# A change to a kernel

A Trainium2 kernel in raw Bass. Each change is traced through the code before it is run; then its result is given, and at the end why.

## The inputs

From the reference program:

~~~python
kernel_name = 'mk_metaformer_d1_conv_nhwc128_321da1'
~~~

The reference program's inputs, by name, type and shape:

~~~text
x: float32 [16, 128, 128, 128]
L0_conv_wq: float32 [128, 128]
L0_conv_bq: float32 [128]
L0_conv_wk: float32 [128, 128]
L0_conv_bk: float32 [128]
L0_conv_wv: float32 [128, 128]
L0_conv_bv: float32 [128]
L0_conv_wo: float32 [128, 128]
L0_conv_bo: float32 [128]
L0_conv_gamma: float32 [128]
L0_conv_beta: float32 [128]
L0_ffn_gate_w: float32 [64, 128]
L0_ffn_gate_b: float32 [64]
L0_ffn_weight1: float32 [64, 129, 512]
L0_ffn_weight2: float32 [64, 513, 128]
~~~

## The kernel

This version passes the check below. Parts that the changes do not touch are left out, as marked.

~~~python
from contextlib import ExitStack
import concourse.bass as bass
from concourse import mybir
F32 = mybir.dt.float32
U32 = mybir.dt.uint32
ALU = mybir.AluOpType
ACT = mybir.ActivationFunctionType
AX = mybir.AxisListType.X
P = 128
W = 128
TI = 4
NI = P // TI
IC = 4
NK = NI // IC
TC = TI * IC
CW = TC * W
IW = TI * W
XR = 4
NO = 3
HEADS = 8
E = 64
K = 8
EPS_C, EPS_O, EPS_T = 1e-6, 1e-5, 1e-5
SI = 8
NS = NI // SI
# ... lines 26 to 44 stand in the diff
    out_v = out.rearrange("b c h w -> c b (h w)")
    rows_v = out.rearrange("b c h w -> (b c h) w")
    with ExitStack() as ctx:
        def sb(name, shape, dt=F32):
            return ctx.enter_context(nc.sbuf_tensor(name, shape, dt))
        def bank(name):
            return ctx.enter_context(nc.psum_tensor(name, [P, 512], F32))
        def sem(name):
            return ctx.enter_context(nc.semaphore(name))
# ... lines 54 to 91 stand in the diff
        pos = sb("pos", [P, 2 * NS * K])
        hot = sb("hot", [P, K, 2 * NS * K])
        tok8 = sb("tok8", [P, K]); e8 = sb("e8", [P, K]); eL = sb("eL", [P, 2, NS])
        sm = sb("sm", [P, 2 + 2 * NS])
        top8 = sb("top8", [P, K])
        TV = sb("TV", [P, NB * 4])
        TK = sb("TK", [P, NB * 4])
# ... lines 99 to 114 left out
        EQ = place(0, NB, 4, P)
        D = place(0, 2, 4, P)
        first = place(0, 2, 4, P)
        before = place(0, P)
        fold = place(0, E)
        FW = place(0, 2, 4, E)
# ... lines 121 to 131 left out
        V = place(1, 2, 4, W)
        CS = 4
        C = place(1, CS, 4, W)
        WR = 8
        wring = place(1, WR, 2 * HID)
# ... lines 137 to 153 stand in the diff
        s_rows = [sem(f"s_rows{i}") for i in range(4)]; s_sc = [sem(f"s_sc{i}") for i in range(CS)]
        s_w = [sem(f"s_w{i}") for i in range(WR)]
        tnames = ("rowf idx diag row eq fst nf idxs rbn rvar rln rr wv cen fw pmm p_done "
                  "bt btc h hb ht o ot xt v cmm c").split()
        R_ = {n: sem("r_" + n) for n in tnames}
        def val(b):
            c, it = b
            return c if it is None else it * 2 + c
        def cnt(b, per, extra):
            c, it = b
            base = c * per + extra
            return base if it is None else it * (2 * per) + base
        def item(b, t, lag, per=1):
            c, it = b
            off, i = divmod(t - lag, NI)
# ... lines 169 to 174 stand in the diff
            return n if it is None and rest == 0 and 0 <= n < NB else None
        def wait(eng, s, value):
            if not (isinstance(value, int) and value <= 0):
                eng.wait_ge(s, value)
        def dma_uses(b, extra=0):
            c, it = b
# ... lines 181 to 192 stand in the diff
        def utile(b, i, j):
            o = (i % IC) * IW + j * W
            return U[:, b[0] % 2, i // IC, o:o + W]
        def pair(ap, n):
            return ap[:, 2 * n * W:(2 * n + 2) * W].rearrange("p (h w) -> p w h", h=2)
        NCONST = 16 * 11
# ... lines 199 to 206 stand in the diff
            sp.dma_start(bet[:, :], beta.rearrange("(a n) -> a n", a=1).to_broadcast([P, W])).then_inc(s_const, 16)
            sp.dma_start(gwn[:, 0, :], gate_w).then_inc(s_const, 16)
            for g in range(2):
                sp.dma_start(gb2[g * E:(g + 1) * E, :], gate_b.rearrange("(e a) -> e a", a=1)).then_inc(s_const, 16)
            def body(b):
# ... lines 212 to 218 stand in the diff
                    if r := item(b, t, L_STORE, IC):
                        a, k = r
                        n = a[0] % 2 * NK + k
                        wait(sp, s_acc[n], dma_uses(a))
                        bv = val(a)
# ... lines 224 to 230 stand in the diff
            sp.dma_start(b1s, w1[:, W, :]).then_inc(s_bias, 16)
            sp.dma_start(b2s, w2[:, HID, :]).then_inc(s_bias, 16)
            def weights(e, n, s, first):
                if not first:
# ... lines 235 to 243 left out
            for q in range(CS):
                sp.wait_ge(s_sc[q], 64 * (NB // CS))
        @block.gpsimd
        def _(pool):
            gp = nc.gpsimd
# ... lines 249 to 254 stand in the diff
            hd = P // HEADS
            mv = mask[:, :].rearrange("p (h d) -> p h d", d=hd)
            gp.affine_select(out=mv, in_=mv, compare_op=ALU.is_ge, fill=-1e30, base=0,
                             pattern=[[-hd, HEADS], [0, hd]], channel_multiplier=1).then_inc(s_iota, 1)
            for g in range(2):
                pv = pick[:, g, :].rearrange("p (r e) -> p r e", r=2)
                gp.affine_select(out=pv, in_=pv, compare_op=ALU.not_equal, fill=1.0, base=-g * E,
                                 pattern=[[0, 2], [-1, E]], channel_multiplier=1).then_inc(s_iota, 1)
            pool.wait_ge(s_iota, 7)
            gp.affine_select(out=mv, in_=mv, compare_op=ALU.is_ge, fill=-1e30, base=hd - 1,
                             pattern=[[hd, HEADS], [0, hd]], channel_multiplier=-1).then_inc(s_iota, 1)
# ... lines 266 to 279 stand in the diff
                    gp.memset(before, 1.0).then_inc(s_prep, 1)
                    gp.memset(allone, 1.0).then_inc(s_prep, 1)
                    gp.iota(boff, pattern=[[HW, NB]], base=0, channel_multiplier=0,
                            allow_small_or_imprecise_dtypes=True).then_inc(s_prep, 1)
                    pool.wait_ge(s_prep, 3)
                    gp.affine_select(out=before, in_=before, compare_op=ALU.is_gt, fill=0.0,
                                     base=0, pattern=[[-1, P]], channel_multiplier=1).then_inc(s_prep, 1)
                pool.wait_ge(R_["idx"], n + 1)
                wait(pool, R_["rbn"], n - 3)
                for j in range(4):
                    gp.indirect_dma_start(out=R[:, n, j, :], out_offset=None, in_=rows_v,
                                          in_offset=bass.IndirectOffsetOnAxis(ap=idx[:, n, j:j + 1], axis=0),
# ... lines 292 to 323 stand in the diff
            for g in range(0, NB, CS):
                for j in range(4):
                    for n in range(g, g + CS):
                        q = n % CS
# ... lines 328 to 331 left out
                        gp.indirect_dma_start(out=rows_v,
                                              out_offset=bass.IndirectOffsetOnAxis(ap=idxs[:, n, j:j + 1], axis=0),
                                              in_=C[:, q, j, :], in_offset=None,
                                              bounds_check=NB * P * P - 1, oob_is_err=False,
                                              compute_op=ALU.add).then_inc(s_sc[q], 16)
        @block.scalar
# ... lines 338 to 343 stand in the diff
                        a, i = r
                        act.wait_ge(S["tru"], cnt(a, NI, i + 1))
                        wait(act, S["gram"], cnt(a, NI, i - 1))
                        sc.activation(UT[:, i % 2, :], T0[:, :], ACT.Copy).then_inc(S["ut_ready"], 1)
# ... lines 348 to 388 stand in the diff
                        act.wait_ge(S["seg_nm"], cnt(a, NS, s + 1))
                        sc.activation(LTS[:, s % 2, :], LTS[:, s % 2, :], ACT.Exp, bias=NM[:, a[0] % 2, s:s + 1],
                                      accum_out=CD[:, a[0] % 2, 2 * NS * K + s:2 * NS * K + s + 1]).then_inc(S["seg_exp"], 1)
                    if (r := item(b, t, S_ATT, NI)):
                        a, _ = r
# ... lines 394 to 396 left out
                    if (r := item(b, t, S_TEXP, NI)):
                        a, _ = r
# ... lines 399 to 415 left out
            for n in range(NB):
                act.wait_ge(R_["cmm"], n + 1)
                wait(act, s_sc[n % CS], n // CS * 64)
                sc.activation(C[:, n % CS, :, :].rearrange("p j w -> p (j w)"), O[n % 2][:, :], ACT.Copy).then_inc(R_["c"], 1)
        @block.tensor
        def _(pe):
# ... lines 422 to 443 stand in the diff
                        pe.wait_ge(S["ut_ready"], cnt(a, NI, i + 1))
                        if i == 0:
# ... lines 446 to 459 stand in the diff
                        pe.wait_ge(S["seg_exp"], cnt(a, NS, NS))
                        c, it = a
                        pe.wait_ge(S["mt_ready"], cnt(a, 1, 2 if it is not None else min(2, NB - c)))
                        n = 2 * NS * K + NS
# ... lines 464 to 478 stand in the diff
                        pe.wait_ge(S["a1s"], cnt(a, 1, 1))
                        te.matmul(MB[:, 0:P], wT[:, 0, :], A1s[:, :], start=True, stop=False)
                        te.matmul(MB[:, 0:P], bqk[:, 0, :], hbk[:, :], start=False, stop=True).then_inc(S["att"], 1)
                    if (r := item(b, t, S_WP, NI)):
                        a, _ = r
                        pe.wait_ge(S["p_ready"], cnt(a, 1, 1))
                        te.matmul(MB[:, 0:P], At[:, :], wT[:, 2, :], start=True, stop=True).then_inc(S["wp"], 1)
# ... lines 486 to 529 stand in the diff
                        te.matmul((G, O[2])[n % 2][:, :], allone, D[:, n % 2, :, :].rearrange("p j w -> p (j w)"),
                                  start=True, stop=True).then_inc(R_["row"], 1)
                    if (n := late(b, t, S_POOL + 1)) is not None:
                        pe.wait_ge(R_["fw"], n + 1)
                        wait(pe, R_["p_done"], n - 1)
                        for j in range(4):
                            last = te.matmul(O[n % 2][:, 0:E], R[:, n, j, :], FW[:, n % 2, j, :], start=(j == 0), stop=(j == 3))
# ... lines 537 to 545 left out
            def hidden(n, s, uses):
                pe.wait_ge(s_w[s], uses)
                for c in range(HC):
                    last = te.matmul((G, O[2])[s % 2][:, c * NB:(c + 1) * NB], wring[:, s, c * P:(c + 1) * P],
                                     PT[:, bass.ds(n, 1), :], start=True, stop=True)
                last.then_inc(R_["h"], 1)
            def output(n, s):
                pe.wait_ge(R_["ht"], n + 1)
                wait(pe, R_["ot"], n - 1)
                for c in range(HC):
                    last = te.matmul((T0, T1)[s % 2][:, 0:NB], wring[:, s, HID + c * P:HID + (c + 1) * P],
# ... lines 557 to 571 left out
            for n in range(NB):
# ... lines 573 to 577 left out
                for j in range(4):
                    last = te.matmul(O[n % 2][:, j * P:(j + 1) * P], EQ[:, n, j, :], V[:, n % 2, j, :], start=True, stop=True)
                last.then_inc(R_["cmm"], 1)
        @block.vector
        def _(dve):
# ... lines 583 to 589 left out
            link(ve.tensor_scalar(hbk[:, :], bqk[:, 1, :], float(HW), None, ALU.mult))
            link(ve.tensor_reduce(gws[:, 0:1], gwn[:, 0, :], AX, ALU.add))
            link(ve.tensor_scalar(gws[:, 1:2], gws[:, 0:1], 1.0 / W, None, ALU.mult))
            ve.tensor_scalar(gwn[:, 1, :], gwn[:, 0, :], gws[:, 1:2], None, ALU.subtract).then_inc(s_setup, 1)
# ... lines 594 to 623 stand in the diff
                        n = 2 * NS * K + NS
                        mv = MB[:, 0:2 * n].rearrange("p (g n) -> p g n", g=2)
                        ve.tensor_copy(XV[:, :, :], mv[:, :, 0:NS * K])
                        ve.tensor_copy(XT[:, :, :], mv[:, :, NS * K:2 * NS * K])
                        ve.tensor_copy(XS[:, :, :], mv[:, :, 2 * NS * K:n]).then_inc(S["crossed"], 1)
# ... lines 629 to 636 left out
                        dve.wait_ge(S["t1"], cnt(a, 4, 2))
                        ve.tensor_copy(tpf[:, :], tp[:, :]).then_inc(S["t1"], 1)
                        dve.wait_ge(S["t1"], cnt(a, 4, 3))
# ... lines 640 to 650 stand in the diff
                        ve.tensor_copy(A1s[:, :], MB[:, 0:P]).then_inc(S["a1s"], 1)
                    if (r := item(b, t, S_ATT, NI)):
                        a, _ = r
                        dve.wait_ge(S["att"], cnt(a, 1, 1))
                        ve.scalar_tensor_tensor(At[:, :], MB[:, 0:P], SCALE, mask[:, :], ALU.mult, ALU.add).then_inc(S["att_s"], 1)
                        dve.wait_ge(S["att_s"], cnt(a, 1, 1))
                        ve.tensor_reduce(mx[:, 0:1], At[:, :], AX, ALU.max, negate=True).then_inc(S["nmx"], 1)
                    if (r := item(b, t, S_ATT + 1, NI)):
                        a, _ = r
# ... lines 660 to 662 left out
                        ve.tensor_scalar(At[:, :], At[:, :], mx[:, 2:3], None, ALU.mult).then_inc(S["p_ready"], 1)
                    if (r := item(b, t, S_WP, NI)):
                        a, _ = r
                        dve.wait_ge(S["wp"], cnt(a, 1, 1))
                        ve.tensor_copy(WPs[:, :], MB[:, 0:P]).then_inc(S["wps"], 1)
                    if (r := item(b, t, S_MT, NI)):
# ... lines 669 to 681 stand in the diff
                        if i % IC == 0:
# ... lines 683 to 719 stand in the diff
                        ve.max(CD[:, q, s * K:(s + 1) * K], LTS[:, s % 2, :]).then_inc(S["seg_v"], 1)
                    if (r := item(b, t, L_MAXI, SI)):
                        a, s = r
# ... lines 723 to 725 left out
                        ve.max_index(CI[:, q, s * K:(s + 1) * K], CD[:, q, s * K:(s + 1) * K], LTS[:, s % 2, :]).then_inc(S["seg_i"], 1)
                        ve.tensor_scalar(NM[:, q, s:s + 1], CD[:, q, s * K:s * K + 1], -1.0, None, ALU.mult).then_inc(S["seg_nm"], 1)
                    if (r := item(b, t, S_CAND, NI)):
                        a, _ = r
# ... lines 730 to 740 stand in the diff
                        M = 2 * NS * K
                        dve.wait_ge(S["t1"], cnt(a, 4, 4))
                        xt = XT[:, :, :].rearrange("p g n -> p (g n)").unsqueeze(1).to_broadcast([P, K, M])
                        ve.tensor_tensor(hot[:, :, :], hot[:, :, :], xt, ALU.mult).then_inc(S["t2"], 1)
                        dve.wait_ge(S["t2"], cnt(a, 5, 1))
                        ve.tensor_reduce(tok8[:, :], hot[:, :, :], AX, ALU.add).then_inc(S["t2"], 1)
                    if (r := item(b, t, S_FIN, NI)):
                        a, _ = r
# ... lines 749 to 756 left out
                        bv = val(a)
                        for g in range(2):
                            h = slice(g * E, (g + 1) * E)
                            ve.tensor_scalar(TV[h, bass.ds(bv * 4, 4)], e8[h, g * 4:g * 4 + 4], sm[h, 1:2], None, ALU.mult)
                            last = ve.tensor_copy(TK[h, bass.ds(bv * 4, 4)], tok8[h, g * 4:g * 4 + 4])
# ... lines 762 to 770 left out
                    if (n := late(b, t, S_POOL)) is not None:
# ... lines 772 to 775 left out
                        for m in range(2):
                            last = ve.bn_stats(stR[:, q, 2 * m:2 * m + 2, :].rearrange("p n s -> p (n s)"),
# ... lines 778 to 784 left out
                        ve.tensor_tensor(wvb[:, q, :], TV[:, n * 4:n * 4 + 4], rR[:, q, :], ALU.mult).then_inc(R_["wv"], 1)
# ... lines 786 to 848 left out
~~~

## The check

Each version is built for the chip and then run in the instruction-level simulator with its race detector on. The run must end, and the outputs must be finite and agree with the reference within bounds. A version can fail by a data race, a semaphore race, a deadlock, NaN or inf, wrong values, a read of memory that it has not written, or a refusal by the build. The simulator fills memory that was never written with NaN and refuses most reads of bytes that still belong to an earlier tile.

## Change 1, to the kernel above

~~~diff
--- before.py
+++ after.py
@@ -26,19 +26,18 @@
 SW = SI * TI // 2 * P
 HID = 512
 HC = HID // P
-L_LOAD, L_BNA, L_STA, L_U, L_TRU, L_UT, L_GRAM = 0, 6, 10, 11, 17, 18, 19
-S_MUT, S_G, S_A1, S_ATT, S_WP, S_MT = 49, 51, 52, 53, 55, 56
-L_MY, L_BNO, L_N, L_GB = 57, 58, 59, 60
-L_BNZ, L_STZ, L_STORE = 67, 71, 66
-L_TRZ, L_ZT, L_LOG, L_SC, L_TR2, L_LTE = 70, 71, 72, 73, 73, 74
-L_MAX, L_MAXI, L_EXP = 82, 86, 87
-S_CAND, S_CROSS, S_TOP, S_TEXP, S_FIN = 111, 112, 112, 114, 115
+L_LOAD, L_BNA, L_RA, L_NMU, L_U, L_TRU, L_UT, L_GRAM = 0, 6, 10, 11, 12, 14, 15, 16
+S_G, S_A1, S_ATT, S_WP, S_MT = 48, 50, 51, 53, 54
+L_MY, L_BNO, L_RO, L_Y, L_BETA, L_ACC = 55, 56, 57, 59, 60, 64
+L_BNZ, L_STORE, L_RZ, L_ZN = 67, 67, 71, 72
+L_TRZ, L_ZT, L_LOG, L_LTE = 73, 74, 75, 76
+L_MAX, L_MAXI, L_EXP = 85, 87, 88
+S_CAND, S_CROSS, S_TOP, S_TEXP, S_FIN = 112, 113, 114, 115, 116
 S_GATH, S_POOL, STEP = 70, 72, 1
 def program(nc, x, wq, bq, wk, bk, wv, wo, gamma, beta, gate_w, gate_b, w1, w2, out):
     NB = x.shape[0]
     HW = x.shape[2] * x.shape[3]
     SCALE = float(HW) ** -0.5
-    LOOP0, LOOPS = 4, (NB - 4) // 2
     LAST = NB + 3
     assert LAST * NI > S_FIN + (NB - 1) * NI and LAST * NI > NB * NI + S_POOL + STEP * (NB - 1)
     x_v = x.rearrange("b c h w -> c b (h w)")
@@ -54,38 +53,38 @@
         U = sb("U", [P, 2, NK, CW])
         xa = sb("xa", [P, XR, CW])
         UT = sb("UT", [P, 2, IW])
-        zT = sb("zT", [P, 2, IW])
-        Ls = sb("Ls", [P, 2, TI * E])
+        zT = sb("zT", [P, 3, IW])
+        zn = sb("zn", [P, 2, IW])
         LTS = sb("LTS", [P, 2, SW])
         ident = sb("ident", [P, P])
         pick = sb("pick", [P, 2, P])
         gam = sb("gam", [P, W])
         bet = sb("bet", [P, W])
         mask = sb("mask", [P, P])
-        nat = sb("nat", [P, 4, P])
+        wvn = sb("wvn", [P, P])
         wT = sb("wT", [P, 3, P])
         bqk = sb("bqk", [1, 2, P])
         hbk = sb("hbk", [1, P])
         gwn = LTS[0:E, 0, 0:2 * W].rearrange("p (n w) -> p n w", n=2)
+        nat = LTS[:, 1, 0:3 * P].rearrange("p (n f) -> p n f", n=3)
         gws = sb("gws", [E, 2])
         gwT = sb("gwT", [P, E])
         gb2 = sb("gb2", [P, 1])
         stA = sb("stA", [P, 2, TC, 3])
-        vA = sb("vA", [P, TC]); sA = sb("sA", [P, TC]); rA = sb("rA", [P, 2, TC])
-        MU = sb("MU", [P, 2, P])
-        MUT = sb("MUT", [P, 2, P])
-        Gs = sb("Gs", [P, P]); A1s = sb("A1s", [P, P]); At = sb("At", [P, P])
-        WPs = sb("WPs", [P, P])
+        sA = sb("sA", [P, TC]); rA = sb("rA", [P, 2, TC]); nA = sb("nA", [P, 2, TC])
+        eps = sb("eps", [P, 3])
+        Gs = sb("Gs", [P, P]); A1s = sb("A1s", [P, P])
+        At, WPs = Gs, A1s
         mx = sb("mx", [P, 3])
         MT = sb("MT", [P, 2, P])
-        stO = sb("stO", [P, 2, TI, 3])
-        vO = sb("vO", [P, 2, TI]); sO = sb("sO", [P, 2, TI]); rO = sb("rO", [P, 2, TI]); mO = sb("mO", [P, 2, TI])
+        stO = sb("stO", [P, 2, 2 * TI, 3])
+        sO = sb("sO", [P, 2 * TI]); rO = sb("rO", [P, 2, 2 * TI])
         stZ = sb("stZ", [P, 2, TC, 3])
-        vZ = sb("vZ", [P, TC]); sZ = sb("sZ", [P, TC]); rZ = sb("rZ", [P, 2, TC])
+        sZ = sb("sZ", [P, TC]); rZ = sb("rZ", [P, 2, TC])
         CD = sb("CD", [P, 2, 2 * NS * K + NS])
         CI = sb("CI", [P, 2, NS * K], U32)
         NM = sb("NM", [P, 2, NS])
-        ci = sb("ci", [P, 2, NS * K], U32)
+        ci = sb("ci", [P, 3, NS * K], U32)
         soff = sb("soff", [P, NS * K])
         XV = sb("XV", [P, 2, NS * K]); XT = sb("XT", [P, 2, NS * K]); XS = sb("XS", [P, 2, NS])
         tv = sb("tv", [P, K]); tp = sb("tp", [P, K], U32); tpf = sb("tpf", [P, K]); ng = sb("ng", [P, 1])
@@ -137,17 +136,16 @@
         R = xa[:, :, :].rearrange("p a (b j w) -> p (a b) j w", j=4, w=W)
         w1v = w1.rearrange("e d h -> d e h")
         w2v = w2[:, 0:HID, :].rearrange("e (c p) o -> p e c o", p=P)
-        T0, T1, G, LM, LT = (bank(n) for n in ("T0", "T1", "G", "LM", "LT"))
+        T0, T1, G, MB, LT = (bank(n) for n in ("T0", "T1", "G", "MB", "LT"))
         O = [bank(f"O{i}") for i in range(NO)]
-        L, MB = LM[:, 0:TI * E], LM[:, TI * E:512]
-        s_const = sem("s_const"); s_iota = sem("s_iota"); s_setup = sem("s_setup"); s_wtp = sem("s_wtp"); s_wtc = sem("s_wtc")
+        s_const = sem("s_const"); s_iota = sem("s_iota"); s_eps = sem("s_eps"); s_setup = sem("s_setup"); s_wtp = sem("s_wtp"); s_wtc = sem("s_wtc")
         s_x = [sem(f"s_x{i}") for i in range(XR)]
         s_acc = [sem(f"s_acc{i}") for i in range(2 * NK)]
         s_store = [sem(f"s_store{i}") for i in range(2 * NK)]
         s_setup_dve = sem("s_setup_dve")
-        names = ("a_bn a_var a_ln a_rstd a_mu u_ready tru ut_ready gram mut muts g g_copied a1 a1s att att_s "
-                 "nmx pexp prs p_ready wp wps mt mt_ready my o_bn o_var o_ln o_r o_rs n_done pool_g gb "
-                 "z_bn z_var z_ln z_r trz zt_ready lg l_scaled tr2 lt_done seg_v seg_i seg_nm seg_exp "
+        names = ("a_bn a_ln a_rstd a_nmu u_ready tru ut_ready gram g_copied a1 a1s att att_s "
+                 "nmx pexp prs p_ready wp wps mt mt_ready my o_bn o_ln o_r scaled y gb "
+                 "z_bn z_ln z_r zn trz zt_ready lg lt_done seg_v seg_i seg_nm seg_exp "
                  "tick c1 cand cross crossed t1 t2 texp fin").split()
         S = {n: sem("s_" + n) for n in names}
         s_tail = sem("s_tail"); s_prep = sem("s_prep"); s_bias = sem("s_bias")
@@ -169,6 +167,9 @@
             if it is None and not 0 <= c + off < NB:
                 return None
             return ((c + off, it), i // per) if i % per == 0 else None
+        def pair_of(b, t, lag):
+            r = item(b, t, lag)
+            return (r[0], r[1] // 2) if r and r[1] % 2 == 1 else None
         def late(b, t, start):
             c, it = b
             n, rest = divmod((c - NB) * NI + t - start, STEP)
@@ -181,12 +182,7 @@
             base = 16 * (c // 2 + 1 + extra)
             return base if it is None else it * 16 + base
         def bodies(eng, body):
-            for c in range(LOOP0):
-                body((c, None))
-            with eng.Fori(0, LOOPS) as it:
-                body((LOOP0, it))
-                body((LOOP0 + 1, it))
-            for c in range(NB, LAST):
+            for c in range(LAST):
                 body((c, None))
         def chunk(b, k):
             return U[:, b[0] % 2, k, :]
@@ -199,8 +195,9 @@
         block = ctx.enter_context(nc.Block())
         @block.sync
         def _(sp):
-            for i, w in enumerate((wq, wk, wv, wo)):
+            for i, w in enumerate((wq, wk, wo)):
                 sp.dma_start(nat[:, i, :], w).then_inc(s_const, 16)
+            sp.dma_start(wvn[:, :], wv).then_inc(s_const, 16)
             sp.dma_start(bqk[:, 0, :], bq.rearrange("(a n) -> a n", a=1)).then_inc(s_const, 16)
             sp.dma_start(bqk[:, 1, :], bk.rearrange("(a n) -> a n", a=1)).then_inc(s_const, 16)
             sp.dma_start(gam[:, :], gamma.rearrange("(a n) -> a n", a=1).to_broadcast([P, W])).then_inc(s_const, 16)
@@ -212,7 +209,7 @@
                 for t in range(NI):
                     if r := item(b, t, L_LOAD, IC):
                         a, k = r
-                        wait(sp, S["u_ready"], cnt(a, NK, k - XR + 1))
+                        wait(sp, S["u_ready"], cnt(a, NI, IC * (k - XR + 1)))
                         bv = val(a)
                         sp.dma_start(xa[:, k % XR:k % XR + 1, :],
                                      x_v[:, bass.ds(bv, 1), k * CW:(k + 1) * CW]).then_inc(s_x[k % XR], 16)
@@ -224,7 +221,7 @@
                         sp.dma_start(out_v[:, bass.ds(bv, 1), k * CW:(k + 1) * CW],
                                      U[:, a[0] % 2, k:k + 1, :]).then_inc(s_store[n], 16)
             bodies(sp, body)
-            sp.wait_ge(S["trz"], NB * NI)
+            sp.wait_ge(S["zn"], NB * NI)
             for n in range(2 * NK):
                 sp.wait_ge(s_store[n], 16 * (NB // 2))
             sp.sem_inc(s_tail, 1)
@@ -249,6 +246,8 @@
             gp.memset(ident[:, :], 0.0).then_inc(s_iota, 1)
             gp.memset(mask[:, :], 0.0).then_inc(s_iota, 1)
             gp.memset(pick[:, :, :], 0.0).then_inc(s_iota, 1)
+            for n, e in enumerate((EPS_C, EPS_O, EPS_T)):
+                gp.memset(eps[:, n:n + 1], e).then_inc(s_eps, 1)
             pool.wait_ge(s_iota, 3)
             gp.affine_select(out=ident[:, :], in_=ident[:, :], compare_op=ALU.not_equal, fill=1.0, base=0,
                              pattern=[[-1, P]], channel_multiplier=1).then_inc(s_iota, 1)
@@ -266,14 +265,16 @@
             for g in range(2):
                 pool.wait_ge(s_iota, 8 + g)
                 gp.iota(soff[g * E:(g + 1) * E, :].rearrange("p (s k) -> p s k", k=K),
-                        pattern=[[2 * SI * TI // 2, NS], [0, K]], base=g, channel_multiplier=0,
+                        pattern=[[SI * TI, NS], [0, K]], base=g * TI, channel_multiplier=0,
                         allow_small_or_imprecise_dtypes=True).then_inc(s_iota, 1)
             pool.wait_ge(s_iota, 10)
             gp.iota(pos[:, :], pattern=[[1, 2 * NS * K]], base=0, channel_multiplier=0,
                     allow_small_or_imprecise_dtypes=True).then_inc(s_iota, 1)
             pool.wait_ge(s_const, NCONST)
-            gam_b = gam[:, :].unsqueeze(1).to_broadcast([P, 2 * TI, W])
-            bet_b = bet[:, :].unsqueeze(1).to_broadcast([P, 2 * TI, W])
+            bet_b = bet[:, :].unsqueeze(1).to_broadcast([P, TI, W])
+            def rows(a, i):
+                o = i % IC * IW
+                return chunk(a, i // IC)[:, o:o + IW].rearrange("p (h w) -> p h w", w=W)
             def gather(n):
                 if n == 0:
                     pool.wait_ge(s_tail, 1)
@@ -292,32 +293,39 @@
                                           ).then_inc(s_rows[n % 4], 16)
             def body(b):
                 for t in range(NI):
-                    if r := item(b, t, L_U, IC):
+                    if r := item(b, t, L_NMU, IC):
                         a, k = r
                         pool.wait_ge(S["a_rstd"], cnt(a, NK, k + 1))
-                        wait(pool, S["trz"], cnt(a, NI, IC * k + IC - 2 * NI))
-                        wait(pool, s_store[a[0] % 2 * NK + k], dma_uses(a, -1))
-                        gp.tensor_tensor(chunk(a, k).rearrange("p (h w) -> p h w", w=W),
-                                         xa[:, k % XR, :].rearrange("p (h w) -> p h w", w=W),
-                                         rA[:, k % 2, :].unsqueeze(2).to_broadcast([P, TC, W]),
-                                         ALU.mult).then_inc(S["u_ready"], 1)
-                    if r := item(b, t, L_GB):
-                        a, i = r
-                        if i % 2 == 1:
-                            p = i // 2
-                            pool.wait_ge(S["n_done"], cnt(a, NI, i + 1))
-                            o = p % 2 * 2 * IW
-                            v = chunk(a, i // IC)[:, o:o + 2 * IW].rearrange("p (h w) -> p h w", w=W)
-                            gp.tensor_tensor(v, v, gam_b, ALU.mult).then_inc(S["pool_g"], 1)
-                            pool.wait_ge(S["pool_g"], cnt(a, NI // 2, p + 1))
-                            gp.tensor_tensor(v, v, bet_b, ALU.add).then_inc(S["gb"], 1)
-                            if p % 2 == 1:
-                                k = i // IC
-                                pool.wait_ge(S["gb"], cnt(a, NI // 2, p + 1))
-                                bv = val(a)
-                                gp.dma_start(U[:, a[0] % 2, k:k + 1, :],
-                                             x_v[:, bass.ds(bv, 1), k * CW:(k + 1) * CW],
-                                             accum_op=ALU.add).then_inc(s_acc[a[0] % 2 * NK + k], 16)
+                        wait(pool, S["u_ready"], cnt(a, NI, IC * (k - 1)))
+                        gp.tensor_tensor(nA[:, k % 2, :], stA[:, k % 2, :, 1], rA[:, k % 2, :], ALU.mult).then_inc(S["a_nmu"], 1)
+                        pool.wait_ge(S["a_nmu"], cnt(a, 2 * NK, 2 * k + 1))
+                        gp.tensor_scalar(nA[:, k % 2, :], nA[:, k % 2, :], -1.0, None, ALU.mult).then_inc(S["a_nmu"], 1)
+                    if r := item(b, t, L_BETA):
+                        a, i = r
+                        pool.wait_ge(S["y"], cnt(a, NI, i + 1))
+                        gp.tensor_tensor(rows(a, i), rows(a, i), bet_b, ALU.add).then_inc(S["gb"], 1)
+                    if r := item(b, t, L_Y):
+                        a, i = r
+                        pool.wait_ge(S["scaled"], cnt(a, NI, i + 1))
+                        pool.wait_ge(S["o_r"], cnt(a, NI // 2, i // 2 + 1))
+                        gp.tensor_tensor(rows(a, i), rows(a, i),
+                                         rO[:, i // 2 % 2, i % 2 * TI:(i % 2 + 1) * TI].unsqueeze(2).to_broadcast([P, TI, W]),
+                                         ALU.mult).then_inc(S["y"], 1)
+                    if r := item(b, t, L_ACC, IC):
+                        a, k = r
+                        pool.wait_ge(S["gb"], cnt(a, NI, IC * k + IC))
+                        bv = val(a)
+                        gp.dma_start(U[:, a[0] % 2, k:k + 1, :],
+                                     x_v[:, bass.ds(bv, 1), k * CW:(k + 1) * CW],
+                                     accum_op=ALU.add).then_inc(s_acc[a[0] % 2 * NK + k], 16)
+                    if r := item(b, t, L_ZN):
+                        a, i = r
+                        k = i // IC
+                        pool.wait_ge(S["z_r"], cnt(a, NK, k + 1))
+                        wait(pool, S["trz"], cnt(a, NI, i - 1))
+                        gp.tensor_tensor(zn[:, i % 2, :].rearrange("p (h w) -> p h w", w=W), rows(a, i),
+                                         rZ[:, k % 2, i % IC * TI:(i % IC + 1) * TI].unsqueeze(2).to_broadcast([P, TI, W]),
+                                         ALU.mult).then_inc(S["zn"], 1)
                     if (n := late(b, t, S_GATH)) is not None:
                         gather(n)
             bodies(pool, body)
@@ -338,6 +346,7 @@
         def _(act):
             sc = nc.scalar
             sc.preload_act_table_set("natural_log_exp_and_others")
+            act.wait_ge(s_eps, 3)
             def body(b):
                 for t in range(NI):
                     if r := item(b, t, L_UT):
@@ -348,41 +357,48 @@
                     if r := item(b, t, L_ZT):
                         a, i = r
                         act.wait_ge(S["trz"], cnt(a, NI, i + 1))
-                        wait(act, S["lg"], cnt(a, NI, i - 1))
-                        sc.activation(zT[:, i % 2, :], T1[:, :], ACT.Copy).then_inc(S["zt_ready"], 1)
-                    if r := item(b, t, L_BNO):
-                        a, i = r
-                        act.wait_ge(S["o_var"], cnt(a, NI, i + 1))
-                        sc.activation(sO[:, i % 2, :], vO[:, i % 2, :], ACT.Ln).then_inc(S["o_ln"], 1)
-                        act.wait_ge(S["o_ln"], cnt(a, NI, i + 1))
-                        sc.activation(rO[:, i % 2, :], sO[:, i % 2, :], ACT.Exp, scale=-0.5).then_inc(S["o_r"], 1)
-                    if r := item(b, t, L_LTE):
-                        a, i = r
-                        act.wait_ge(S["tr2"], cnt(a, NI, i + 1))
-                        s = i // SI
-                        if i % SI == 0:
+                        wait(act, S["lg"], cnt(a, NI // 2, (i - 3) // 2 + 1 if i >= 3 else (0, 0, -1)[i]))
+                        sc.activation(zT[:, i % 3, :], T1[:, :], ACT.Copy).then_inc(S["zt_ready"], 1)
+                    if r := pair_of(b, t, L_LTE):
+                        a, p = r
+                        act.wait_ge(S["lg"], cnt(a, NI // 2, p + 1))
+                        s = p // (SI // 2)
+                        if p % (SI // 2) == 0:
                             wait(act, S["seg_exp"], cnt(a, NS, s - 1))
-                        o = i % SI * TI * E
-                        sc.activation(LTS[:, s % 2, o:o + TI * E], LT[:, 0:TI * E], ACT.Identity,
+                        o = p % (SI // 2) * IW
+                        sc.activation(LTS[:, s % 2, o:o + IW], LT[:, :], ACT.Identity,
                                       bias=gb2[:, 0:1]).then_inc(S["lt_done"], 1)
-                    if r := item(b, t, L_N):
-                        a, i = r
-                        act.wait_ge(S["o_rs"], cnt(a, NI, i + 1))
+                    if r := pair_of(b, t, L_RO):
+                        a, p = r
+                        act.wait_ge(S["o_bn"], cnt(a, NI, 2 * p + 2))
+                        sc.activation(sO[:, :], stO[:, p % 2, :, 2], ACT.Ln, scale=1.0 / W, bias=eps[:, 1:2]).then_inc(S["o_ln"], 1)
+                        act.wait_ge(S["o_ln"], cnt(a, NI // 2, p + 1))
+                        wait(act, S["y"], cnt(a, NI, 2 * p - 2))
+                        sc.activation(rO[:, p % 2, :], sO[:, :], ACT.Exp, scale=-0.5).then_inc(S["o_r"], 1)
+                    if r := item(b, t, L_RA, IC):
+                        a, k = r
+                        act.wait_ge(S["a_bn"], cnt(a, NI, IC * k + IC))
+                        sc.activation(sA[:, :], stA[:, k % 2, :, 2], ACT.Ln, scale=1.0 / W, bias=eps[:, 0:1]).then_inc(S["a_ln"], 1)
+                        act.wait_ge(S["a_ln"], cnt(a, NK, k + 1))
+                        wait(act, S["a_nmu"], cnt(a, 2 * NK, 2 * (k - 1)))
+                        sc.activation(rA[:, k % 2, :], sA[:, :], ACT.Exp, scale=-0.5).then_inc(S["a_rstd"], 1)
+                    if r := item(b, t, L_U):
+                        a, i = r
+                        k = i // IC
+                        act.wait_ge(S["a_nmu"], cnt(a, 2 * NK, 2 * k + 2))
+                        wait(act, S["zn"], cnt(a, NI, i + 1 - 2 * NI))
+                        wait(act, s_store[a[0] % 2 * NK + k], dma_uses(a, -1))
                         for j in range(TI):
-                            last = sc.activation(utile(a, i, j), O[i % NO][:, j * W:(j + 1) * W], ACT.Identity,
-                                                 scale=rO[:, i % 2, j:j + 1], bias=mO[:, i % 2, j:j + 1])
-                        last.then_inc(S["n_done"], 1)
-                    if r := item(b, t, L_STA, IC):
+                            h = i % IC * TI + j
+                            last = sc.activation(utile(a, i, j), xa[:, k % XR, h * W:(h + 1) * W], ACT.Identity,
+                                                 scale=rA[:, k % 2, h:h + 1], bias=nA[:, k % 2, h:h + 1])
+                        last.then_inc(S["u_ready"], 1)
+                    if r := item(b, t, L_RZ, IC):
                         a, k = r
-                        act.wait_ge(S["a_var"], cnt(a, NK, k + 1))
-                        sc.activation(sA[:, :], vA[:, :], ACT.Ln).then_inc(S["a_ln"], 1)
-                        act.wait_ge(S["a_ln"], cnt(a, NK, k + 1))
-                        sc.activation(rA[:, k % 2, :], sA[:, :], ACT.Exp, scale=-0.5).then_inc(S["a_rstd"], 1)
-                    if r := item(b, t, L_STZ, IC):
-                        a, k = r
-                        act.wait_ge(S["z_var"], cnt(a, NK, k + 1))
-                        sc.activation(sZ[:, :], vZ[:, :], ACT.Ln).then_inc(S["z_ln"], 1)
+                        act.wait_ge(S["z_bn"], cnt(a, NI, IC * k + IC))
+                        sc.activation(sZ[:, :], stZ[:, k % 2, :, 2], ACT.Ln, scale=1.0 / W, bias=eps[:, 2:3]).then_inc(S["z_ln"], 1)
                         act.wait_ge(S["z_ln"], cnt(a, NK, k + 1))
+                        wait(act, S["zn"], cnt(a, NI, IC * (k - 1)))
                         sc.activation(rZ[:, k % 2, :], sZ[:, :], ACT.Exp, scale=-0.5).then_inc(S["z_r"], 1)
                     if r := item(b, t, L_EXP, SI):
                         a, s = r
@@ -422,22 +438,43 @@
             te = nc.tensor
             pe.wait_ge(s_iota, 7)
             pe.wait_ge(s_const, NCONST)
-            for n, i in enumerate((0, 1, 3)):
-                last = te.transpose(T0[:, n * P:(n + 1) * P], nat[:, i, :], ident[:, :])
+            for n in range(3):
+                last = te.transpose(T0[:, n * P:(n + 1) * P], nat[:, n, :], ident[:, :])
             last.then_inc(s_wtp, 1)
             pe.wait_ge(s_setup, 1)
-            te.transpose(L[:, 0:E], gwn[:, 1, :], ident[0:E, 0:E]).then_inc(s_wtp, 1)
+            te.transpose(MB[:, 0:E], gwn[:, 1, :], ident[0:E, 0:E]).then_inc(s_wtp, 1)
             pe.wait_ge(s_wtc, 2)
             def product(a, i):
                 if i == 0:
                     pe.wait_ge(S["mt_ready"], cnt(a, 1, 1))
-                wait(pe, S["n_done"], cnt(a, NI, i - NO + 1 if i >= NO else i - 1))
+                wait(pe, S["scaled"], cnt(a, NI, i - NO + 1 if i >= NO else (-1, 0, -2)[i]))
                 o = i % IC * IW
                 te.matmul(O[i % NO][:, :], MT[:, a[0] % 2, :], chunk(a, i // IC)[:, o:o + IW],
                           start=True, stop=True).then_inc(S["my"], 1)
             def body(b):
                 for t in range(NI):
-                    if (r := item(b, t, L_MY)) and r[1] >= 2:
+                    if r := pair_of(b, t, L_LOG):
+                        a, p = r
+                        pe.wait_ge(S["zt_ready"], cnt(a, NI, 2 * p + 2))
+                        wait(pe, S["lt_done"], cnt(a, NI // 2, p))
+                        for g in range(2):
+                            last = te.matmul(LT[g * E:(g + 1) * E, :], gwT[:, :], zT[:, (2 * p + g) % 3, :], start=True, stop=True)
+                        last.then_inc(S["lg"], 1)
+                    if r := item(b, t, L_TRU):
+                        a, i = r
+                        pe.wait_ge(S["u_ready"], cnt(a, NI, i + 1))
+                        wait(pe, S["ut_ready"], cnt(a, NI, i))
+                        for j in range(TI):
+                            last = te.transpose(T0[:, j * W:(j + 1) * W], utile(a, i, j), ident[:, :])
+                        last.then_inc(S["tru"], 1)
+                    if r := item(b, t, L_TRZ):
+                        a, i = r
+                        pe.wait_ge(S["zn"], cnt(a, NI, i + 1))
+                        wait(pe, S["zt_ready"], cnt(a, NI, i))
+                        for j in range(TI):
+                            last = te.transpose(T1[:, j * W:(j + 1) * W], zn[:, i % 2, j * W:(j + 1) * W], ident[:, :])
+                        last.then_inc(S["trz"], 1)
+                    if r := item(b, t, L_MY):
                         product(*r)
                     if r := item(b, t, L_GRAM):
                         a, i = r
@@ -446,14 +483,8 @@
                             wait(pe, S["g_copied"], cnt(a, 1, 0))
                         for j in range(TI):
                             v = UT[:, i % 2, j * W:(j + 1) * W]
-                            last = te.matmul(G[:, 0:P], v, v, start=(i == 0 and j == 0), stop=False)
+                            last = te.matmul(G[:, 0:P], v, v, start=(i == 0 and j == 0), stop=(i == NI - 1 and j == TI - 1))
                         last.then_inc(S["gram"], 1)
-                        if i == NI - 1:
-                            pe.wait_ge(S["muts"], cnt(a, 1, 1))
-                            te.matmul(G[:, 0:P], MUT[:, 1, :], MUT[:, 0, :], start=False, stop=True).then_inc(S["g"], 1)
-                    if any(item(b, t, stage, NI) for stage in (S_CROSS, S_MUT, S_A1, S_ATT, S_WP, S_MT)):
-                        if r := item(b, t - 1, L_LOG):
-                            pe.wait_ge(S["l_scaled"], cnt(r[0], NI, r[1] + 1))
                     if (r := item(b, t, S_CROSS, NI)):
                         a, _ = r
                         pe.wait_ge(S["cand"], cnt(a, 1, 1))
@@ -464,15 +495,11 @@
                         for g in range(2):
                             last = te.matmul(MB[:, g * n:(g + 1) * n], pick[:, g, :], CD[:, a[0] % 2, :], start=True, stop=True)
                         last.then_inc(S["cross"], 1)
-                    if (r := item(b, t, S_MUT, NI)):
-                        a, _ = r
-                        pe.wait_ge(S["a_mu"], cnt(a, NK, NK))
+                    if (r := item(b, t, S_A1, NI)):
+                        a, _ = r
+                        pe.wait_ge(S["g_copied"], cnt(a, 1, 1))
                         wait(pe, S["crossed"], cnt(a, 1, -1))
                         wait(pe, S["mt_ready"], cnt(a, 1, 0))
-                        te.transpose(MB[:, 0:P], MU[:, a[0] % 2, :], ident[:, :]).then_inc(S["mut"], 1)
-                    if (r := item(b, t, S_A1, NI)):
-                        a, _ = r
-                        pe.wait_ge(S["g_copied"], cnt(a, 1, 1))
                         te.matmul(MB[:, 0:P], Gs[:, :], wT[:, 1, :], start=True, stop=True).then_inc(S["a1"], 1)
                     if (r := item(b, t, S_ATT, NI)):
                         a, _ = r
@@ -486,44 +513,7 @@
                     if (r := item(b, t, S_MT, NI)):
                         a, _ = r
                         pe.wait_ge(S["wps"], cnt(a, 1, 1))
-                        te.matmul(MB[:, 0:P], nat[:, 2, :], WPs[:, :], start=True, stop=True).then_inc(S["mt"], 1)
-                    if r := item(b, t, L_TRU):
-                        a, i = r
-                        if i % IC == 0:
-                            pe.wait_ge(S["u_ready"], cnt(a, NK, i // IC + 1))
-                        wait(pe, S["ut_ready"], cnt(a, NI, i))
-                        for j in range(TI):
-                            last = te.transpose(T0[:, j * W:(j + 1) * W], utile(a, i, j), ident[:, :])
-                        last.then_inc(S["tru"], 1)
-                    if r := item(b, t, L_TR2):
-                        a, i = r
-                        pe.wait_ge(S["l_scaled"], cnt(a, NI, i + 1))
-                        wait(pe, S["lt_done"], cnt(a, NI, i))
-                        for j in range(TI // 2):
-                            last = te.transpose(LT[:, j * P:(j + 1) * P], Ls[:, i % 2, j * P:(j + 1) * P], ident[:, :])
-                        last.then_inc(S["tr2"], 1)
-                    if r := item(b, t, L_LOG):
-                        a, i = r
-                        pe.wait_ge(S["zt_ready"], cnt(a, NI, i + 1))
-                        wait(pe, S["l_scaled"], cnt(a, NI, i))
-                        for stage, read in ((S_CROSS, "crossed"), (S_MUT, "muts"), (S_A1, "a1s"), (S_ATT, "att_s"),
-                                            (S_WP, "wps"), (S_MT, "mt_ready")):
-                            if m := item(b, t, stage, NI):
-                                pe.wait_ge(S[read], cnt(m[0], 1, 1))
-                        for j in range(TI):
-                            last = te.matmul(L[:, j * E:(j + 1) * E], zT[:, i % 2, j * W:(j + 1) * W], gwT[:, :],
-                                             start=True, stop=True)
-                        last.then_inc(S["lg"], 1)
-                    if r := item(b, t, L_TRZ):
-                        a, i = r
-                        if i % IC == 0:
-                            pe.wait_ge(s_acc[a[0] % 2 * NK + i // IC], dma_uses(a))
-                        wait(pe, S["zt_ready"], cnt(a, NI, i))
-                        for j in range(TI):
-                            last = te.transpose(T1[:, j * W:(j + 1) * W], utile(a, i, j), ident[:, :])
-                        last.then_inc(S["trz"], 1)
-                    if (r := item(b, t, L_MY)) and r[1] < 2:
-                        product(*r)
+                        te.matmul(MB[:, 0:P], wvn[:, :], WPs[:, :], start=True, stop=True).then_inc(S["mt"], 1)
                     if (n := late(b, t, S_POOL)) is not None:
                         pe.wait_ge(R_["diag"], n + 1)
                         wait(pe, R_["eq"], n - 1)
@@ -594,30 +584,26 @@
             dve.wait_ge(s_wtp, 1)
             ve.tensor_copy(wT[:, :, :], T0[:, 0:3 * P].rearrange("p (n f) -> p n f", n=3)).then_inc(s_wtc, 1)
             dve.wait_ge(s_wtp, 2)
-            ve.tensor_copy(gwT[:, :], L[:, 0:E]).then_inc(s_wtc, 1)
+            ve.tensor_copy(gwT[:, :], MB[:, 0:E]).then_inc(s_wtc, 1)
             dve.wait_ge(s_iota, 11)
             def body(b):
                 for t in range(NI):
                     if (r := item(b, t, S_G, NI)):
                         a, _ = r
-                        dve.wait_ge(S["g"], cnt(a, 1, 1))
+                        dve.wait_ge(S["gram"], cnt(a, NI, NI))
                         ve.tensor_copy(Gs[:, :], G[:, 0:P]).then_inc(S["g_copied"], 1)
                     if r := item(b, t, L_BNO):
                         a, i = r
                         dve.wait_ge(S["my"], cnt(a, NI, i + 1))
+                        wait(dve, S["o_ln"], cnt(a, NI // 2, i // 2 - 1))
+                        o = i % IC * IW
                         for n in range(TI // 2):
-                            last = ve.bn_stats(stO[:, i % 2, 2 * n:2 * n + 2, :].rearrange("p n s -> p (n s)"), pair(O[i % NO], n))
+                            h = i % 2 * TI + 2 * n
+                            last = ve.bn_stats(stO[:, i // 2 % 2, h:h + 2, :].rearrange("p n s -> p (n s)"), pair(O[i % NO], n))
                         last.then_inc(S["o_bn"], 1)
-                        dve.wait_ge(S["o_bn"], cnt(a, NI, i + 1))
-                        ve.tensor_scalar(vO[:, i % 2, :], stO[:, i % 2, :, 2], 1.0 / W, EPS_O, ALU.mult, ALU.add).then_inc(S["o_var"], 1)
-                    if r := item(b, t, L_SC):
-                        a, i = r
-                        dve.wait_ge(S["lg"], cnt(a, NI, i + 1))
-                        wait(dve, S["tr2"], cnt(a, NI, i - 1))
-                        ve.tensor_tensor(Ls[:, i % 2, :].rearrange("p (h e) -> p h e", e=E),
-                                         L[:, 0:TI * E].rearrange("p (h e) -> p h e", e=E),
-                                         rZ[:, i // IC % 2, i % IC * TI:(i % IC + 1) * TI].unsqueeze(2).to_broadcast([P, TI, E]),
-                                         ALU.mult).then_inc(S["l_scaled"], 1)
+                        ve.tensor_tensor(chunk(a, i // IC)[:, o:o + IW].rearrange("p (h w) -> p h w", w=W),
+                                         O[i % NO][:, :].rearrange("p (h w) -> p h w", w=W),
+                                         gam[:, :].unsqueeze(1).to_broadcast([P, TI, W]), ALU.mult).then_inc(S["scaled"], 1)
                     if (r := item(b, t, S_TOP, NI)):
                         a, _ = r
                         dve.wait_ge(S["cross"], cnt(a, 1, 1))
@@ -640,11 +626,6 @@
                         M = 2 * NS * K
                         ve.tensor_tensor(hot[:, :, :], pos[:, :].unsqueeze(1).to_broadcast([P, K, M]),
                                          tpf[:, :].unsqueeze(2).to_broadcast([P, K, M]), ALU.is_equal).then_inc(S["t1"], 1)
-                    if (r := item(b, t, S_MUT, NI)):
-                        a, _ = r
-                        dve.wait_ge(S["mut"], cnt(a, 1, 1))
-                        ve.tensor_copy(MUT[:, 0, :], MB[:, 0:P])
-                        ve.tensor_scalar(MUT[:, 1, :], MB[:, 0:P], -float(W), None, ALU.mult).then_inc(S["muts"], 1)
                     if (r := item(b, t, S_A1, NI)):
                         a, _ = r
                         dve.wait_ge(S["a1"], cnt(a, 1, 1))
@@ -669,13 +650,6 @@
                         a, _ = r
                         dve.wait_ge(S["mt"], cnt(a, 1, 1))
                         ve.tensor_copy(MT[:, a[0] % 2, :], MB[:, 0:P]).then_inc(S["mt_ready"], 1)
-                    if r := item(b, t, L_STA + 1, IC):
-                        a, k = r
-                        dve.wait_ge(S["a_rstd"], cnt(a, NK, k + 1))
-                        ve.tensor_tensor(MU[:, a[0] % 2, k * TC:(k + 1) * TC], stA[:, k % 2, :, 1], rA[:, k % 2, :], ALU.mult).then_inc(S["a_mu"], 1)
-                    if r := item(b, t, L_STZ + 1, IC):
-                        a, k = r
-                        dve.wait_ge(S["z_r"], cnt(a, NK, k + 1))
                     if r := item(b, t, L_BNA):
                         a, i = r
                         k = i // IC
@@ -683,37 +657,25 @@
                             c, it = a
                             base = 16 * (2 * c + k // XR + 1)
                             dve.wait_ge(s_x[k % XR], base if it is None else it * 64 + base)
-                            wait(dve, S["a_mu"], cnt(a, NK, k - 1))
+                            wait(dve, S["a_nmu"], cnt(a, 2 * NK, 2 * (k - 1)))
                         for n in range(TI // 2):
                             j = i % IC * TI + 2 * n
                             last = ve.bn_stats(stA[:, k % 2, j:j + 2, :].rearrange("p n s -> p (n s)"), pair(xa[:, k % XR, :], j // 2))
                         last.then_inc(S["a_bn"], 1)
-                    if r := item(b, t, L_STA, IC):
-                        a, k = r
-                        dve.wait_ge(S["a_bn"], cnt(a, NI, IC * k + IC))
-                        wait(dve, S["u_ready"], cnt(a, NK, k - 1))
-                        ve.tensor_scalar(vA[:, :], stA[:, k % 2, :, 2], 1.0 / W, EPS_C, ALU.mult, ALU.add).then_inc(S["a_var"], 1)
-                    if r := item(b, t, L_BNO):
-                        a, i = r
-                        dve.wait_ge(S["o_r"], cnt(a, NI, i + 1))
-                        ve.scalar_tensor_tensor(mO[:, i % 2, :], stO[:, i % 2, :, 1], -1.0, rO[:, i % 2, :], ALU.mult, ALU.mult).then_inc(S["o_rs"], 1)
                     if r := item(b, t, L_BNZ):
                         a, i = r
                         k = i // IC
                         if i % IC == 0:
                             dve.wait_ge(s_acc[a[0] % 2 * NK + k], dma_uses(a))
+                            wait(dve, S["z_ln"], cnt(a, NK, k - 1))
                         for n in range(TI // 2):
                             j = i % IC * TI + 2 * n
                             last = ve.bn_stats(stZ[:, k % 2, j:j + 2, :].rearrange("p n s -> p (n s)"), pair(chunk(a, k), j // 2))
                         last.then_inc(S["z_bn"], 1)
-                    if r := item(b, t, L_STZ, IC):
-                        a, k = r
-                        dve.wait_ge(S["z_bn"], cnt(a, NI, IC * k + IC))
-                        ve.tensor_scalar(vZ[:, :], stZ[:, k % 2, :, 2], 1.0 / W, EPS_T, ALU.mult, ALU.add).then_inc(S["z_var"], 1)
                     if r := item(b, t, L_MAX, SI):
                         a, s = r
                         q = a[0] % 2
-                        dve.wait_ge(S["lt_done"], cnt(a, NI, SI * s + SI))
+                        dve.wait_ge(S["lt_done"], cnt(a, NI // 2, (SI * s + SI) // 2))
                         if s == 0:
                             wait(dve, S["cross"], cnt(a, 1, -1))
                         dve.sem_inc(S["tick"], 1)
@@ -730,11 +692,14 @@
                         q = a[0] % 2
                         dve.wait_ge(S["seg_i"], cnt(a, NS, NS))
                         ve.tensor_scalar(ci[:, 0, :], CI[:, q, :], P - 1, 7, ALU.bitwise_and, ALU.logical_shift_left)
-                        ve.tensor_scalar(ci[:, 1, :], CI[:, q, :], 7, 1, ALU.logical_shift_right, ALU.logical_shift_left).then_inc(S["c1"], 1)
-                        dve.wait_ge(S["c1"], cnt(a, 2, 1))
+                        ve.tensor_scalar(ci[:, 1, :], CI[:, q, :], 7, None, ALU.logical_shift_right)
+                        ve.tensor_scalar(ci[:, 2, :], CI[:, q, :], 9, 2, ALU.logical_shift_right, ALU.logical_shift_left).then_inc(S["c1"], 1)
+                        dve.wait_ge(S["c1"], cnt(a, 3, 1))
                         tk = CD[:, q, NS * K:2 * NS * K]
                         ve.tensor_tensor(tk, ci[:, 0, :], ci[:, 1, :], ALU.add).then_inc(S["c1"], 1)
-                        dve.wait_ge(S["c1"], cnt(a, 2, 2))
+                        dve.wait_ge(S["c1"], cnt(a, 3, 2))
+                        ve.tensor_tensor(tk, tk, ci[:, 2, :], ALU.add).then_inc(S["c1"], 1)
+                        dve.wait_ge(S["c1"], cnt(a, 3, 3))
                         ve.tensor_tensor(tk, tk, soff[:, :], ALU.add).then_inc(S["cand"], 1)
                     if (r := item(b, t, S_TOP + 1, NI)):
                         a, _ = r
~~~

### Trace

1. Hunks in order.
 - Lags: a new table. `S_GATH, S_POOL, STEP = 70, 72, 1` stays as context. LOOP0 is gone.
 - Buffers: zT gets 3 slots and zn is new. nat becomes a view of LTS slot 1 and wvn is new. nA and eps are new, At/WPs alias Gs/A1s, and MU, MUT and Ls go. stO is widened and ci has 3 rows.
 - PSUM: LM becomes MB as a whole bank. New semaphores are s_eps, a_nmu, scaled, y and zn.
 - `pair_of` is added and `bodies` is fully unrolled.
 - SP: weight loads, the load wait on u_ready per tile, and the tail wait on `S["zn"]`.
 - Pool: eps memsets, soff, NMU, BETA, Y, ACC, ZN, then `gather`.
 - ACT: ZT, LTE, RO, RA, U, RZ.
 - PE: setup transposes, LOG into LT halves, TRZ from zn, Gram without the mean term, A1 waits, MT from wvn.
 - DVE: scaled, bn_stats, no variance ops, candidate index arithmetic.

2. Setup. Constant loads: 4 weights, bq, bk, gam, bet, gwn and two gb2 make 11, which is `NCONST = 16 * 11`. nat and gwn lie in LTS. The first ACT write of LTS comes after `act.wait_ge(S["lg"], ...)`, and lg is a PE increment after the setup transposes. Matmuls complete in program order per the Trainium skill's TensorE page, so both aliases close. eps is written by three memsets on s_eps and ACT waits for 3.

3. Space. zT adds 2048 bytes and zn 4096. Ls gives back 2048, nat less wvn 1536, MU and MUT 2048, At and WPs 1024. Net is about -512, plus a few hundred bytes of small tiles. Growth is negligible. PSUM has 5 + 3 = 8 banks.

4. Do the rings hold at batch edges? O has 3 slots. Tile 0 follows tile 30 of the batch before, needing scaled at base-1, which is `(-1, 0, -2)[0]`. Tile 1 follows 31 (0) and tile 2 follows 29 (-2). All agree. zT: tile 0 follows 30 (pair 15, extra 0), tile 1 follows 31 (0), tile 2 follows 29 (pair 14, extra -1). These agree with `(0, 0, -1)`. A middle tile, i=9, follows 6: pair 3, value (9-3)//2+1 = 4. Correct.

5. Logits and indices. LT partition g*64+e, column j*128+c holds row 8p+4g+j. The in-segment index is (p%4)*512 + j*128 + c. `ci[0]` gives c*128, `ci[1]` gives 4(p%4)+j, `ci[2]` gives 4(p%4), and soff gives 32s+4g. The sum is c*128 + 8p + 4g + j with p = 4s + p%4, as needed. c1 rises 3 per batch and the waits are 1, 2, 3 with cnt 3. The two halves of LT are different quadrants, so `start=True` in each clears only its own has_written bits.

6. MB sharing. Cross of batch a-2 is at tick 49+32a and A1 of batch a at 50+32a, behind `wait(pe, S["crossed"], cnt(a, 1, -1))`. DVE's TOP for a-2 is also at 50+32a and stands before its A1 block. No cycle. Cross waits for MT of batch a-1, at 54+32(a-1), which is earlier. At on Gs: At is written after att, hence after the a1 matmul read Gs. WPs on A1s: written after wp, hence after att read A1s.

7. Main pipeline on Pool. Y of tile i at 59+i needs scaled (56+i) and o_r of its pair (58+2p, before 59+2p). ACC of chunk k at 64+4k needs BETA of tile 4k+3, at 63+4k. ACT's U of batch a, tile i, at 12+i+32a, needs zn of batch a-2, at 8+i+32a. The U buffer is also guarded by s_store. The xa reload needs u_ready at 4(k-3), the last tile of chunk k-4. Nothing circular there.

8. The tail. SP used to end on `S["trz"]`, a PE increment, and now ends on `sp.wait_ge(S["zn"], NB * NI)`, a Pool increment, before `sp.sem_inc(s_tail, 1)`. Pool's `gather(0)` has `if n == 0: pool.wait_ge(s_tail, 1)`. Does Pool issue all its zn work before that wait?
 - xa viewed as R holds (4*4) batches, so NB is 16, though the arithmetic holds for any NB.
 - gather(0): `late(b, t, S_GATH)` gives 0 when (c-NB)*32 + t = 70, so c=NB+2, t=6.
 - ZN at that same t: `divmod(6 - 72, 32)` = (-3, 30), so batch NB-1, tile 30. That block stands before the gather.
 - Tile 31 needs t=7: divmod(-65, 32) = (-3, 31). It follows gather(0) in Pool's stream.

9. Values at that point: zn stands at NB*32 - 1 = 511 for NB=16. SP waits for 512 and never reaches `sem_inc(s_tail, 1)`. Pool sits at `wait_ge(s_tail, 1)` and never issues the 512th zn. `.then_inc(S["zn"], 1)` is the only increment of zn, and the only printed increment of s_tail is SP's. Before the change the last trz was at lag 70+31-32 = NB*32+69 on PE, which did not stand behind Pool's gather. The cycle does not depend on timing, since each engine takes its waits in program order.

10. Remaining tail places. FIN of the last batch is at NB*32+84 and gather 15 at NB*32+85, so its order would hold. The DVE late blocks are partly left out and are not judged.

11. Weighing. Rings, aliases, index arithmetic and bank sharing close. The certain fault is the one-tick overlap of `L_ZN` = 72 with `S_GATH` = 70: Pool waits for SP, which waits for Pool's last zn. No earlier race or bad value was found in the printed lines. The forecast is a deadlock near the end of the run.

Verdict before the run: it deadlocks (chance of passing: 3 in 100).

### Result

The version deadlocked.

~~~text
DeadlockException: Deadlock detected!
simulate(): machine quiescent with 16 timeline(s) still parked — deadlock:
  core 0 I-16088: parked on SemWait { wait: SyncWait { sync_type: semaphore, id: 181, ant_name: Some("s_seg_nm"), wait_mode: sem_ge_imm, wait_value: Some(63), wait_reg: None }, receive_overhead_ns: 8 }
  core 0 I-27284: parked on SemWait { wait: SyncWait { sync_type: semaphore, id: 174, ant_name: Some("s_zn"), wait_mode: sem_ge_imm, wait_value: Some(512), wait_reg: None }, receive_overhead_ns: 12 }
  core 0 I-34276: parked on SemWait { wait: SyncWait { sync_type: semaphore, id: 193, ant_name: Some("s_prep"), wait_mode: sem_ge_imm, wait_value: Some(4), wait_reg: None }, receive_overhead_ns: 7 }
  core 0 I-5754: parked on SemWait { wait: SyncWait { sync_type: semaphore, id: 192, ant_name: Some("s_tail"), wait_mode: sem_ge_imm, wait_value: Some(1), wait_reg: None }, receive_overhead_ns: 35 }
[cut]
~~~

## Trying a fix

Steps 8 and 9 found this fault: I-27284 is SP's wait for `s_zn` at 512, and I-5754 is Pool's for `s_tail` at 1. The waits on `s_prep` 4 and `s_seg_nm` 63 fit engines held behind `gather(0)`. It must follow zn's last tile.

~~~diff
--- before.py
+++ after.py
@@ -34,5 +34,5 @@
 L_MAX, L_MAXI, L_EXP = 85, 87, 88
 S_CAND, S_CROSS, S_TOP, S_TEXP, S_FIN = 112, 113, 114, 115, 116
-S_GATH, S_POOL, STEP = 70, 72, 1
+S_GATH, S_POOL, STEP = 71, 73, 1
 def program(nc, x, wq, bq, wk, bk, wv, wo, gamma, beta, gate_w, gate_b, w1, w2, out):
     NB = x.shape[0]
~~~

`gather(0)` moves to tick NB*32 + 71, where the ZN block of tile 31 stands before it. That tile needs z_r from tick 67 and trz 510 from tick 70, neither behind the gather. Moving `S_POOL` too keeps the tail's spacing. The assertion holds: 608 > 512 + 73 + 15 = 600. The risks are left-out tail blocks at larger lags and wrong values that the deadlock hid; both seem small. Chance of passing: 88 in 100.

The patched version passed the check.

The run confirms that with 71 and 73 the deadlock is gone and the outputs meet the bounds; the patched version was not run on a chip. The patch cures the fault. Both tail starts move one tick later, and no line of the change is undone. No run tested `S_GATH` alone, so whether `S_POOL` had to move is not proven. ZN and `gather(0)` now share a tick, so the cure rests on their order inside `body`.

## Why change 1 failed

The deciding rule comes from the code: each engine takes the waits of its stream in program order, so an increment that stands behind a wait cannot help to satisfy that wait. Before the change SP's tail wait was on `trz`, a PE increment. Pool's last accumulate, which the last `trz` and the last store need, was issued at tick NB*32 + 59, before `gather(0)` at NB*32 + 70, so Pool's wait in `gather(0)` held back nothing that SP needed. The cycle depends on no timing, so a chip would hang as well (not run).

The trace in hindsight. Steps 8 and 9 decided it, and both hold. The 511 is counted from the code; the message shows the awaited value. NB = 16, drawn in step 8 from the size of `xa`, is borne out by that value, which is `NB * NI`. Step 10 left the DVE late blocks unjudged because their lines are partly left out. The pass of the patched version settles, for the simulator, that the remaining rings, aliases and index sums meet the check.

To carry over. When a software-pipelined kernel moves the last use of a buffer to another engine and a tail wait is retargeted to it, compute the tick of the final increment and of the first tail block on that same engine. If that block waits for a signal that needs the final increment, the increment must be issued first.
